# A change to a kernel

A Trainium2 kernel in raw Bass. Each change is traced through the code before it is run; then its result is given, and at the end why.

## The inputs

The reference program's inputs, by name, type and shape:

~~~text
dense_ctx: float32 [2048, 16]
ids: int32 [2048, 32]
tbl_0: float32 [125000, 32]
tbl_1: float32 [1000, 32]
tbl_2: float32 [1000, 32]
tbl_3: float32 [12500, 32]
tbl_4: float32 [1000, 32]
tbl_5: float32 [1000, 32]
tbl_6: float32 [1250, 32]
tbl_7: float32 [1250, 32]
tbl_8: float32 [1250, 32]
tbl_9: float32 [125000, 32]
tbl_10: float32 [12500, 32]
tbl_11: float32 [125000, 32]
tbl_12: float32 [12500, 32]
tbl_13: float32 [12500, 32]
tbl_14: float32 [1250, 32]
tbl_15: float32 [1250, 32]
tbl_16: float32 [1000, 32]
tbl_17: float32 [125000, 32]
tbl_18: float32 [125000, 32]
tbl_19: float32 [12500, 32]
tbl_20: float32 [1250, 32]
tbl_21: float32 [1250, 32]
tbl_22: float32 [1000, 32]
tbl_23: float32 [1250, 32]
tbl_24: float32 [125000, 32]
tbl_25: float32 [125000, 32]
tbl_26: float32 [12500, 32]
tbl_27: float32 [1250, 32]
tbl_28: float32 [1000, 32]
tbl_29: float32 [1250, 32]
tbl_30: float32 [1000, 32]
tbl_31: float32 [1000, 32]
W_top1: float32 [145, 512]
b_top1: float32 [512]
W_top2: float32 [512, 256]
b_top2: float32 [256]
W_top3: float32 [256, 1]
L0_rec_W0: float32 [128, 1024]
L0_rec_b0: float32 [128]
L0_rec_W1: float32 [128, 2048]
L0_rec_b1: float32 [128]
L0_rec_W2: float32 [1, 2048]
L0_rec_b2: float32 [1]
~~~

## The kernel

This version passes the check below. Parts that the changes do not touch are left out, as marked.

~~~python
import concourse.bass as bass
from concourse import mybir
from contextlib import ExitStack
def build(nc, dense_ctx, ids, tables, W_top1, b_top1, W_top2, b_top2, W_top3,
          W0, b0, W1, b1, W2, b2, out):
    f32 = mybir.dt.float32
    f32r = mybir.dt.float32r
    i32 = mybir.dt.int32
    ALU = mybir.AluOpType
    ACT = mybir.ActivationFunctionType
    AX = mybir.AxisListType
    BATCH, F = ids.shape
    D = tables[0].shape[1]
    ND = dense_ctx.shape[1]
    O = W0.shape[0]
    H = O // 2
    P = 128
    NBLK = BATCH // P
    DS = 8
    SPB = D // DS
    NSUP = NBLK * SPB
    W = DS * P
    HW = W // 2
    QW = W // 4
    OFF = (0, 0, F // 2, F // 2)
    FAR = (3, 7, 11, 15)
    NX, NH = 4, 4
    TURN = 4
# ... lines 29 to 31 left out
    L0 = [0, None, 1, 2, 3]
    N0, N1 = len(L0), len(L1)
    STEP = N1 + N0
    PLAIN, CUT = 0, 1
    CUTS = (1, 3, 6, 9, 12, 15)
    FOLD = N1 + L0.index(None)
    KIND = [CUT if p in CUTS or p == FOLD else PLAIN for p in range(STEP)]
    RING = [4, 4]
    NRAW = 2
    assert all(SPB * KIND.count(k) % RING[k] == 0 for k in (PLAIN, CUT))
    assert SPB * KIND.count(CUT) % NRAW == 0
    GRP = 2
    PE_IN, DVE_IN, HI_IN = 4, 6, 6
    AFTER = {PE_IN: [0], PE_IN + 1: [1]}
    def runs(n, f):
        start = 0
        for p in range(1, n + 1):
            if p == n or any(b != a + 1 for a, b in zip(f(p - 1), f(p))):
                yield start, p - start
                start = p
    def x_row(i, p):
        b, r = divmod(p, 32)
        return (r + OFF[b] + (FAR[b] if i is None else i)) % F
    def PIECES(t):
        k = TURN * t
        return [(0, k, P - 16), (P - 16, P - 16 + k, 16 - k), (P - k, 0, k)]
    NPIECES = 3 * (NH - 1)
    NARR = 1 + 3 + sum(1 for i in L0 if i is not None for b in range(4) for _ in
                       runs(32, lambda r: (x_row(i, 32 * b + r), x_row(None, 32 * b + r)))) \
        + sum(1 for i, t in L1 for _ in runs(P, lambda p: (x_row(i, p), (p + TURN * t) % H)))
    ctx = ExitStack()
    with ctx:
        def sb(name, shape, dt=f32):
            return ctx.enter_context(nc.sbuf_tensor(name, shape, dt))
        def ps(name, shape):
            return ctx.enter_context(nc.psum_tensor(name, shape, f32))
        def sem(name):
            return ctx.enter_context(nc.semaphore(name))
# ... lines 70 to 74 left out
        dense_work = sb("dense_work", [P, 32])
        xs = sb("xs", [P, 2, NX, W])
        y_arr = sb("y_arr", [P, W])
        xm = sb("xm", [P, W])
        xq = sb("xq", [P, 4, QW])
        hs = sb("hs", [P, 2, NH, W])
        plain = sb("plain", [P, RING[PLAIN], W])
        raw = sb("raw", [P, NRAW, W])
        high = sb("high", [P, RING[CUT], W], f32r)
        low = sb("low", [P, RING[CUT], W], f32r)
# ... lines 85 to 89 left out
        acc2 = sb("acc2", [P, QW])
        zs = sb("zs", [P, BATCH])
        zsx = sb("zsx", [64, BATCH])
        NPL, NCU = KIND.count(PLAIN), KIND.count(CUT)
        w_plain = sb("w_plain", [P, NPL, O])
        w_high = sb("w_high", [P, NCU, O], f32r)
        w_low = sb("w_low", [P, NCU, O], f32r)
        w2q = sb("w2q", [P, 2, P])
        wt1a = sb("wt1a", [P, T1])
        wt1b = sb("wt1b", [64, T1])
        wt2 = sb("wt2", [P, M1, T2])
# ... lines 101 to 104 left out
        bt1 = sb("bt1", [P, M1])
        bt2 = sb("bt2", [P, M2])
        ident = sb("ident", [P, P])
        sel4 = sb("sel4", [P, 4])
        stage = hs[:, :, :, :].rearrange("p a b c -> p (a b c)")
        w0s = stage[:, 0:F * F]
        w1s = stage[:, F * F:F * F + H * F]
        w1p = stage[:, F * F + H * F:F * F + 2 * H * F]
        w0p = stage[:, F * F + 2 * H * F:F * F + 2 * H * F + N0 * P]
        h1 = stage[:, 0:M1 * HW].rearrange("p (m c) -> p m c", m=M1)
        h2 = stage[:, M1 * HW:(M1 + M2) * HW].rearrange("p (m c) -> p m c", m=M2)
        y_xm = [(y_arr[:, :], xm[:, :]), (hs[:, 1, NH - 2, :], hs[:, 1, NH - 1, :])]
        y = stage[0:1, (M1 + M2) * HW:(M1 + M2) * HW + BATCH]
        Z0 = ps("Z0", [P, W])
        Z1 = ps("Z1", [P, W])
        TP = ps("TP", [P, 2 * HW])
        G = ps("G", [P, HW])
        S = ps("S", [P, HW])
# ... lines 123 to 126 left out
        const_ready = sem("const_ready")
        ident_ready = sem("ident_ready")
        cleared = sem("cleared")
        pool_step = sem("pool_step")
        gathered = sem("gathered")
        pool_held = sem("pool_held")
        sp_held = sem("sp_held")
        e_ready = sem("e_ready")
        w_arranged = sem("w_arranged")
        w_turned = sem("w_turned")
        w_cut = sem("w_cut")
        w_ready = sem("w_ready")
# ... lines 139 to 144 left out
        low_done = sem("low_done")
# ... lines 146 to 148 left out
        y_in = [sem("y_in0"), sem("y_in1")]
# ... lines 150 to 168 left out
        y_out = sem("y_out")
        def count(kind, n, s, last, p):
            return n * (SPB * KIND.count(kind)) + fixed(kind, s, last, p)
        def fixed(kind, s, last, p):
            l0 = KIND[N1:].count(kind)
            return 2 * l0 + s * KIND.count(kind) + KIND[:p].count(kind) \
                - (l0 if last and s == SPB - 1 else 0)
        def window(s, last, into):
            yield from ((s, p) for p in range(into, STEP if more(s, last) else N1))
            if not (last and s == SPB - 1):
                yield from ((s + 1, p) for p in range(into))
        def more(s, last):
            return not (last and s + 2 >= SPB)
        def arrangement(sup):
            src = e_gather[:, :].rearrange("p (f d) -> p d f", d=D)[:, sup * DS:(sup + 1) * DS, :]
            dst = e_work[:, sup * DS:(sup + 1) * DS, :].rearrange("p d (h b r) -> p d h b r", h=2, b=2)
            for half, first, to, n in ((0, 0, 0, F), (1, F // 2, 0, F // 2), (1, 0, F // 2, F // 2)):
                yield (dst[:, :, half, :, to:to + n],
                       src[:, :, first:first + n].unsqueeze(2).to_broadcast([P, DS, 2, n]))
        block = ctx.enter_context(nc.Block())
        @block.sync
        def _(sp):
            sp.dma_start(ids_all[:, :].rearrange("p (n f) -> p n f", f=F),
                         ids.rearrange("(n p) f -> p n f", p=P)).then_inc(ids_in, 16)
            sp.dma_start(dense_all[:, :].rearrange("p (n f) -> p n f", f=ND),
                         dense_ctx.rearrange("(n p) f -> p n f", p=P)).then_inc(dense_in, 16)
            sp.dma_start(w0s, W0).then_inc(w_in, 16)
            sp.dma_start(w1s[0:H, :], W1[H:O, :]).then_inc(w_in, 16)
            sp.dma_start(w1s[H:O, :], W1[0:H, :]).then_inc(w_in, 16)
# ... lines 198 to 222 left out
            def wait(semaphore, value):
                sp.wait_ge(semaphore, value)
                sp.sem_inc(sp_held, 1)
            def spread_y(slot, m, used, y_dst, xm_dst):
                x0 = xs[:, slot, 0, :]
                wait(t_evac, m * GRP + GRP)
                used()
                for b in range(4):
                    src = 64 * (b // 2) + FAR[b]
                    sp.dma_start(y_dst[32 * b:32 * b + 32, :], x0[src:src + 32, :]).then_inc(y_in[slot], 16)
                for half in range(2):
                    sp.dma_start(xm_dst[64 * half:64 * half + 64, :],
                                 x0[64 - 64 * half:128 - 64 * half, :]).then_inc(y_in[slot], 16)
            def spread_x(slot, m, used):
                wait(t_evac, m * GRP + GRP)
                for i in range(1, NX):
                    used(i)
                    for b in range(4):
                        src = 64 * (b // 2) + i
                        sp.dma_start(xs[32 * b:32 * b + 32, slot, i, :],
                                     xs[src:src + 32, slot, 0, :]).then_inc(x_in[slot][i], 16)
            def spread_h(slot, m):
                wait(h_ready, m * 2 + 2)
                for t in range(1, NH):
                    for dst, src, n in PIECES(t):
                        sp.dma_start(hs[dst:dst + n, slot, t, :], hs[src:src + n, slot, 0, :])\
                            .then_inc(h_in[slot], 16)
            spread_y(0, 0, lambda: None, *y_xm[0])
            spread_x(0, 0, lambda i: None)
# ... lines 252 to 255 left out
            def one_block(n, last):
                for s in range(SPB):
                    if not more(s, last):
                        continue
                    def products(p):
                        wait(plain_done, count(PLAIN, n, s, last, p))
                        wait(raw_done, count(CUT, n, s, last, p))
                    spread_y(s % 2, n * SPB + (s + 2), lambda: products(0), *y_xm[0])
                    spread_x(s % 2, n * SPB + (s + 2), lambda i: products(NH * (i + 1)))
                    spread_h(s % 2, n * SPB + (s + 2))
# ... lines 266 to 271 left out
        NSMALL = (12 + 6) * 16
        READY = 3 * SPB + 1
        @block.gpsimd
        def _(pool):
            pool.sem_inc(r_free, 1)
            def held():
                pool.sem_inc(pool_held, 1)
            def gather(m, fields):
                held()
                for f in fields:
                    nc.gpsimd.indirect_dma_start(
                        e_gather[:, f * D:(f + 1) * D], None, tables[f],
                        bass.IndirectOffsetOnAxis(ids_cur[:, f:f + 1], 0)).then_inc(gathered, 16)
                pool.wait_ge(gathered, m * (16 * F) + 16 * (fields[-1] + 1))
# ... lines 286 to 297 left out
            def arrange(m):
                for sup in range(SPB):
                    for dst, src in arrangement(sup):
                        nc.gpsimd.tensor_copy(dst, src).then_inc(e_ready, 1)
                nc.gpsimd.tensor_copy(dense_work[:, 0:ND], dense_all[:, bass.ds(m * ND, ND)])\
                    .then_inc(e_ready, 1)
                pool.wait_ge(e_ready, m * READY + READY)
            def fetch_ids(m, at):
                nc.gpsimd.tensor_copy(ids_cur[:, :], ids_all[:, bass.ds(m * F, F)])\
                    .then_inc(pool_step, 1)
                at += 1
                pool.wait_ge(pool_step, at)
                return at
# ... lines 311 to 313 left out
            BEGUN = at
            lo, hi = slice(0, H), slice(H, O)
            def add_direct(rows, count, slot, m, s):
                dst, src = zs[rows, bass.ds(m * P, P)], dsum[rows, slot, :]
                held()
                if s == 0:
                    nc.gpsimd.tensor_copy(dst, src).then_inc(count, 1)
                else:
                    nc.gpsimd.tensor_tensor(dst, dst, src, ALU.add).then_inc(count, 1)
                pool.wait_ge(count, m * SPB + (s + 1))
            def add_both(n, s, last):
                pool.wait_ge(summed, n * SPB + (s + 3))
                add_direct(lo, zs_low, s % 2, n, s)
                if more(s, last):
                    add_direct(hi, zs_high, s % 2, n + (s + 2) // SPB, (s + 2) % SPB)
            def add_layer2(n, s):
# ... lines 330 to 338 left out
                if s == SPB - 1:
                    held()
                    nc.gpsimd.tensor_tensor(zsx[rows, bass.ds(n * P, P)], acc2[rows, 0:P],
                                            acc2[rows, P:2 * P], ALU.add).then_inc(zs_ready, 1)
                    pool.wait_ge(zs_ready, n + 1)
            BLOCK = 1
            SPREAD = {1: range(0, 8), 2: range(8, 20), 3: range(20, F)}
            def one_block(n, at, copy, fetch, last):
                for s in range(SPB):
                    if s == 1 and copy:
                        pool.wait_ge(t_done, n * (SPB * GRP) + SPB * GRP)
                        held()
                        arrange(n + 1)
                    if s == 1 and fetch:
                        at = fetch_ids(n + 2, at)
                    if fetch and s in SPREAD:
                        gather(n + 2, SPREAD[s])
                    add_both(n, s, last)
                    add_layer2(n, s)
                return at
# ... lines 359 to 364 left out
            one_block(NBLK - 1, at, False, False, True)
        @block.scalar
        def _(act):
            def evac_t(slot, q, gi, n_dense):
                act.wait_ge(t_done, gi + (q + 1))
                if q == 0 and n_dense is not None:
                    nc.scalar.activation(zsx[0:ND, bass.ds(n_dense * P, P)],
                                         S[32:32 + ND, QW:QW + P], ACT.Copy).then_inc(dense_ready, 1)
                for c in range(2):
                    rows = slice(32 * (2 * q + c), 32 * (2 * q + c) + 32)
                    nc.scalar.activation(xq[rows, slot, :],
                                         TP[rows, q * HW + c * QW:q * HW + (c + 1) * QW], ACT.Copy)
                half = slice(q * HW, (q + 1) * HW)
                nc.scalar.activation(xs[:, slot % 2, 0, half], TP[:, half], ACT.Copy)\
                    .then_inc(t_evac, 1)
            def evac_z0(slot, g, tiles, sums):
                act.wait_ge(used[KIND[-1]], tiles + RING[KIND[-1]])
                for part in range(2):
                    nc.scalar.activation(hs[part * H:(part + 1) * H, slot, 0, :], Z0[0:H, :], ACT.Relu,
                                         bias=b0c[0:H, :]).then_inc(h_ready, 1)
                if sums is not None:
                    act.wait_ge(summed, sums)
                nc.scalar.activation(direct[H:O, :], Z0[H:O, :], ACT.Relu,
                                     bias=b0c[H:O, :]).then_inc(d0_ready, 1)
            def high_part(n_before, fix):
                act.wait_ge(raw_done, n_before + (fix + 1))
                act.wait_ge(used[CUT], n_before + (fix + 1))
                nc.scalar.activation(high[:, fix % RING[CUT], :], raw[:, fix % NRAW, :], ACT.Copy)\
                    .then_inc(high_done, 1)
            def high_parts(n, last, tiles):
                for s, p in tiles:
                    if KIND[p] == CUT:
                        high_part(n * (SPB * KIND.count(CUT)), fixed(CUT, s, last, p))
            act.sem_inc(z1h_ready, 1)
            act.wait_ge(dense_in, 16)
            act.wait_ge(const_ready, 3)
            nc.scalar.activation(dense_work[:, 0:ND], dense_all[:, 0:ND], ACT.Copy).then_inc(e_ready, 1)
            act.wait_ge(small_in, NSMALL)
            act.wait_ge(cleared, 6)
            l0 = [KIND[N1:].count(k) for k in (PLAIN, CUT)]
            for g in range(2):
                for q in range(GRP):
                    evac_t(g, q, g * GRP, 0 if g == 0 else None)
            for g in range(2):
                for c in range(l0[CUT]):
                    high_part(0, g * l0[CUT] + c)
                evac_z0(g, g, (g + 1) * l0[KIND[-1]], 1 if g else None)
            high_parts(0, False, [(0, p) for p in range(HI_IN)])
            def one_block(n, last):
                for s in range(SPB):
                    g = n * SPB + s
                    tiles = list(window(s, last, HI_IN))
                    lead = HI_IN - PE_IN
                    for p in range(PE_IN, N1):
                        if tiles and (more(s, last) or p + lead < N1):
                            high_parts(n, last, [tiles.pop(0)])
                        for q in AFTER.get(p, []) if more(s, last) else []:
                            if q == 0:
                                for kind, done in ((PLAIN, plain_done), (CUT, raw_done)):
                                    act.wait_ge(done, count(kind, n, s, last, NH))
                            evac_t((s + 2) % 4, q, n * (SPB * GRP) + (s + 2) * GRP,
                                   n + 1 if s + 2 == SPB else None)
                    act.wait_ge(used[KIND[N1 - 1]],
                                count(KIND[N1 - 1], n, s, last, N1) + RING[KIND[N1 - 1]])
                    act.wait_ge(summed, n * SPB + (s + 2))
                    nc.scalar.activation(direct[0:H, :], Z1[0:H, :], ACT.Relu,
                                         bias=b1c[0:H, :]).then_inc(d1_ready, 1)
                    for half in range(2):
                        last_half = nc.scalar.activation(
                            z1h[half * H:(half + 1) * H, :], Z1[H:O, half * HW:(half + 1) * HW],
                            ACT.Relu, bias=b1c[H:O, :])
                    last_half.then_inc(z1h_ready, 1)
                    high_parts(n, last, tiles[:-lead] if more(s, last) else [])
                    if more(s, last):
                        evac_z0(s % 2, n * SPB + (s + 2), count(KIND[-1], n, s, last, STEP),
                                n * SPB + (s + 2))
                        tiles = tiles[-lead:]
                    high_parts(n, last, tiles)
                    act.wait_ge(s_done, g + 1)
                    act.wait_ge(r_free, g + 1)
                    nc.scalar.activation(r2[32:36, :], S[0:4, 0:QW], ACT.Relu,
                                         bias=b2c[:, :]).then_inc(r_ready, 1)
# ... lines 447 to 449 left out
            with act.Fori(0, BATCH // HW) as c:
# ... lines 451 to 459 left out
                act.wait_ge(top3_done, c + 1)
                nc.scalar.activation(y[:, bass.ds(c * HW, HW)], G[0:1, :], ACT.Copy).then_inc(y_ready, 1)
        @block.vector
        def _(dve):
            nc.vector.memset(zsx[:, :], 0.0).then_inc(cleared, 1)
            nc.vector.memset(sel4[:, :], 0.0).then_inc(cleared, 1)
            dve.wait_ge(cleared, 2)
            for q in range(4):
                nc.vector.memset(sel4[32 * q:32 * q + 32, q:q + 1], 1.0).then_inc(cleared, 1)
            dve.wait_ge(w_in, 3 * 16)
            narranged = 0
            nc.vector.memset(w0p, 0.0).then_inc(w_arranged, 1)
            dve.wait_ge(w_arranged, 1)
            narranged += 1
            def diagonal(w, a, b, n):
                at = a * F + b
                return w[:, at:at + (F + 1) * (n - 1) + 1:F + 1]
            for t, i in enumerate(L0):
                if i is None:
                    pieces = [(32 * b, F // 2, 0, F // 2) for b in range(3)]
                else:
                    pieces = [(p, n, x_row(i, p), x_row(None, p)) for b in range(4) for p, n in
                              ((32 * b + p, n) for p, n in
                               runs(32, lambda r: (x_row(i, 32 * b + r), x_row(None, 32 * b + r))))]
                for p, n, a, b in pieces:
                    dst = w0p[:, t * P + p:t * P + p + n]
                    if a == b:
                        nc.vector.tensor_copy(dst, diagonal(w0s, a, b, n)).then_inc(w_arranged, 1)
                    else:
                        nc.vector.tensor_tensor(dst, diagonal(w0s, a, b, n), diagonal(w0s, b, a, n),
                                                ALU.add).then_inc(w_arranged, 1)
            for tile, (i, t) in enumerate(L1):
                for p, n in runs(P, lambda p: (x_row(i, p), (p + TURN * t) % H)):
                    nc.vector.tensor_copy(w1p[:, tile * P + p:tile * P + p + n],
                                          diagonal(w1s, (p + TURN * t) % H, x_row(i, p), n))\
                        .then_inc(w_arranged, 1)
            dve.wait_ge(w_turned, 2)
            turned = [(Z1, TP)[p // 8][:, p % 8 * O:(p % 8 + 1) * O] for p in range(N1)] \
                + [Z0[:, t * O:(t + 1) * O] for t in range(N0)]
            at = [0, 0]
            parts = []
            for kind, src in zip(KIND, turned):
                if kind == PLAIN:
                    nc.vector.tensor_copy(w_plain[:, at[PLAIN], :], src).then_inc(w_ready, 1)
                else:
                    nc.vector.tensor_copy(w_high[:, at[CUT], :], src).then_inc(w_cut, 1)
                    parts.append(src)
                at[kind] += 1
            dve.wait_ge(w_cut, NCU)
            for k, src in enumerate(parts):
                nc.vector.tensor_tensor(w_low[:, k, :], src, w_high[:, k, :].bitcast(f32),
                                        ALU.subtract).then_inc(w_ready, 1)
            dve.wait_ge(w_ready, NPL + NCU)
            fold = KIND[:FOLD].count(CUT)
            nc.vector.tensor_copy(w_high[32:64, fold, :], w_low[32:64, fold, :].bitcast(f32))\
                .then_inc(w_ready, 1)
            dve.wait_ge(gathered, 16 * F)
            dve.wait_ge(e_ready, 1)
            for sup in range(SPB):
                for dst, src in arrangement(sup):
                    nc.vector.tensor_copy(dst, src).then_inc(e_ready, 1)
            waiting = []
            def low_part():
                for n_before, fix, fold in waiting:
                    dve.wait_ge(high_done, n_before + (fix + 1))
                    rows = slice(64, P) if fold else slice(0, P)
                    part = high[rows, fix % RING[CUT], :]
                    dst = part if fold else low[:, fix % RING[CUT], :]
                    nc.vector.tensor_tensor(dst, raw[rows, fix % NRAW, :], part.bitcast(f32),
                                            ALU.subtract).then_inc(low_done, 1)
                waiting.clear()
            def product(kind, n_before, fix, in0, in1, fold=False):
                if kind == PLAIN:
                    dve.wait_ge(used[PLAIN], n_before + (fix + 1))
                    nc.vector.tensor_tensor(plain[:, fix % RING[PLAIN], :], in0, in1, ALU.mult)\
                        .then_inc(plain_done, 1)
                    low_part()
                else:
                    nc.vector.tensor_tensor(raw[:, fix % NRAW, :], in0, in1, ALU.mult)\
                        .then_inc(raw_done, 1)
                    low_part()
                    waiting.append((n_before, fix, fold))
            def layer0(slot, t, n_before, fix, nth, y, xm):
                i = L0[t]
                if t == 0:
                    dve.wait_ge(y_in[slot], nth * (16 * 6) + 16 * 6)
                elif i is not None:
                    dve.wait_ge(x_in[slot][i], nth * (16 * 4) + 16 * 4)
                product(KIND[N1 + t], n_before, fix, xs[:, slot, i or 0, :],
                        xm if i is None else y, i is None)
            def sum_direct(rows, slot):
                nc.vector.tensor_reduce(dsum[rows, slot, :],
                                        direct[rows, :].rearrange("p (d b) -> p b d", b=P),
                                        AX.X, ALU.add).then_inc(summed, 1)
            def tiles_of(n, last, tiles):
                for s, p in tiles:
                    n_before, fix = n * (SPB * KIND.count(KIND[p])), fixed(KIND[p], s, last, p)
                    if p >= N1:
                        layer0(s % 2, p - N1, n_before, fix,
                               n * (SPB // 2) + (s + 2) // 2, *y_xm[0])
                        continue
                    if p == 0:
                        per = 16 * NPIECES
                        dve.wait_ge(h_in[s % 2], n * (per * SPB // 2) + per * (s // 2 + 1))
                    i, t = L1[p]
                    product(KIND[p], n_before, fix, xs[:, s % 2, i, :], hs[:, s % 2, t, :])
            for g in range(2):
                for t in range(N0):
                    kind = KIND[N1 + t]
                    layer0(g, t, 0, g * KIND[N1:].count(kind) + KIND[N1:N1 + t].count(kind), 0, *y_xm[g])
            dve.wait_ge(d0_ready, 1)
            sum_direct(slice(H, O), 0)
            tiles_of(0, False, [(0, p) for p in range(DVE_IN)])
            low_part()
            dve.wait_ge(d0_ready, 2)
            sum_direct(slice(H, O), 1)
            def one_block(n, last):
                for s in range(SPB):
                    tiles_of(n, last, window(s, last, DVE_IN))
                    low_part()
                    dve.wait_ge(g_done, n * SPB + (s + 1))
                    nc.vector.tensor_tensor(v2[:, :], G[:, 0:QW], xq[:, s, :], ALU.mult)\
                        .then_inc(v_done, 1)
                    dve.wait_ge(d1_ready, n * SPB + (s + 1))
                    if more(s, last):
                        dve.wait_ge(d0_ready, n * SPB + (s + 3))
                        dve.wait_ge(zs_high, n * SPB + (s + 1))
                        sum_direct(slice(0, O), s % 2)
                    else:
                        dve.wait_ge(zs_low, n * SPB + (s - 1))
                        sum_direct(slice(0, H), s % 2)
            with dve.Fori(0, NBLK - 1) as n:
# ... lines 592 to 594 left out
        def _(pe):
            for kind in (PLAIN, CUT):
                pe.sem_inc(used[kind], RING[kind])
            pe.wait_ge(ident_ready, 1)
            pe.wait_ge(w_arranged, NARR)
            for t in range(N0):
                last = nc.tensor.transpose(Z0[:, t * O:(t + 1) * O], w0p[:, t * P:(t + 1) * P],
                                           ident[:, :])
            last.then_inc(w_turned, 1)
# ... lines 604 to 608 left out
            def turn(s, q):
                if s == 0 and q == 0:
                    nc.tensor.matmul(S[32:64, QW:QW + P], dense_work[:, :], ident[:, :],
                                     start=True, stop=True)
                for e in range(4):
                    last = nc.tensor.transpose(TP[:, q * HW + e * P:q * HW + (e + 1) * P],
                                               e_work[:, DS * s + 4 * q + e, :], ident[:, :])
                last.then_inc(t_done, 1)
            def tile(n_before, fix, p):
                Z, first, end = (Z1, 0, N1) if p < N1 else (Z0, N1, STEP)
                kind = KIND[p]
                w = KIND[:p].count(kind)
                slot = fix % RING[kind]
                if kind == PLAIN:
                    passes = [(w_plain, plain, plain_done)]
                elif p == FOLD:
                    passes = [(w_high, high, low_done)]
                else:
                    passes = [(w_high, high, high_done), (w_low, high, None), (w_high, low, low_done)]
                for k, (wt, features, done) in enumerate(passes):
                    if done is not None:
                        pe.wait_ge(done, n_before + (fix + 1))
                    for b in range(2):
                        cols = slice(b * HW, (b + 1) * HW)
                        last = nc.tensor.matmul(Z[:, cols], wt[:, w, :], features[:, slot, cols],
                                                start=(p == first and k == 0),
                                                stop=(p == end - 1 and k == len(passes) - 1))
                last.then_inc(used[kind], 1)
            pe.wait_ge(w_ready, NPL + NCU + 1)
            for g in range(2):
                pe.wait_ge(e_ready, 1 + 3 * (g + 1))
                for q in range(GRP):
                    if g:
                        pe.wait_ge(t_evac, q + 1)
                    turn(g, q)
            pe.wait_ge(small_in, NSMALL)
            pe.wait_ge(cleared, 6)
            for g in range(2):
                if g:
                    pe.wait_ge(d0_ready, g)
                for t in range(N0):
                    kind = KIND[N1 + t]
                    tile(0, g * KIND[N1:].count(kind) + KIND[N1:N1 + t].count(kind), N1 + t)
            def layer2_products(n, s):
                pe.wait_ge(z1h_ready, n * SPB + (s + 2))
                for c in range(2):
                    last = nc.tensor.matmul(G[:, 0:QW], w2q[:, c, :], z1h[:, c * QW:(c + 1) * QW],
                                            start=(c == 0), stop=(c == 1))
                last.then_inc(g_done, 1)
            def tile_of(n, s, last, p):
                if p == 0:
                    pe.wait_ge(z1h_ready, n * SPB + (s + 1))
                if p == N1:
                    pe.wait_ge(d0_ready, n * SPB + (s + 2))
                tile(n * (SPB * KIND.count(KIND[p])), fixed(KIND[p], s, last, p), p)
            for p in range(PE_IN):
                tile_of(0, 0, False, p)
            def one_block(n, last):
                for s in range(SPB):
                    after = (s, N1 + 1) if more(s, last) else (s + 1, 1)
                    for here, p in window(s, last, PE_IN):
                        tile_of(n, here, last, p)
                        for q in AFTER.get(p, []) if here == s and more(s, last) else []:
                            if q == 0 and s + 2 == SPB:
                                pe.wait_ge(e_ready, n * READY + 2 * READY)
                            pe.wait_ge(t_evac, n * (SPB * GRP) + (s + 1) * GRP + (q + 1))
                            turn((s + 2) % SPB, q)
                        if (here, p) == after:
                            layer2_products(n, s)
                    if last and s == SPB - 1:
                        layer2_products(n, s)
                    pe.wait_ge(v_done, n * SPB + (s + 1))
                    nc.tensor.matmul(S[0:4, 0:QW], sel4[:, :], v2[:, :], start=True, stop=True)\
                        .then_inc(s_done, 1)
            with pe.Fori(0, NBLK - 1) as n:
                one_block(n, False)
            one_block(NBLK - 1, True)
            pe.wait_ge(z1h_ready, NSUP + 1)
            with pe.Fori(0, BATCH // HW) as c:
                per = HW // P
                pe.wait_ge(zs_ready, c * per + per)
                pe.wait_ge(zs_low, c * (per * SPB) + per * SPB)
                pe.wait_ge(zs_high, c * (per * SPB) + per * SPB)
                pe.wait_ge(dense_ready, c * per + per)
                for m in range(M1):
                    dst = (Z0, Z1)[m // 2][:, m % 2 * HW:(m % 2 + 1) * HW]
                    nc.tensor.matmul(dst, wt1a[:, m * P:(m + 1) * P], zs[:, bass.ds(c * HW, HW)],
                                     start=True, stop=False)
                    nc.tensor.matmul(dst, wt1b[:, m * P:(m + 1) * P], zsx[:, bass.ds(c * HW, HW)],
                                     start=False, stop=True).then_inc(top1_done, 1)
                for k in range(M1):
                    pe.wait_ge(h1_ready, c * M1 + (k + 1))
# ... lines 701 to 710 left out
_INS = (["dense_ctx", "ids"] + [f"tbl_{f}" for f in range(32)]
        + ["W_top1", "b_top1", "W_top2", "b_top2", "W_top3"]
        + [f"L0_rec_{w}" for w in ("W0", "b0", "W1", "b1", "W2", "b2")])
def kernel(**inputs):
# ... lines 715 to 720 left out
    for name in _INS:
        a = _np.ascontiguousarray(inputs[name])
        arrays[f"in_{name}"] = a
        aps[name] = nc.dram_tensor(f"in_{name}", a.shape, _mybir.dt.from_np(a.dtype), kind="ExternalInput").ap()
    batch = inputs["ids"].shape[0]
    out = nc.dram_tensor("out_y", (batch, 1), _mybir.dt.float32, kind="ExternalOutput").ap()
# ... lines 727 to 731 left out
~~~

## The check

Each version is built for the chip and then run in the instruction-level simulator with its race detector on. The run must end, and the outputs must be finite and agree with the reference within bounds. A version can fail by a data race, a semaphore race, a deadlock, NaN or inf, wrong values, a read of memory that it has not written, or a refusal by the build. The simulator fills memory that was never written with NaN and refuses most reads of bytes that still belong to an earlier tile.

## Change 1, to the kernel above

~~~diff
--- before.py
+++ after.py
@@ -33,7 +33,7 @@
     N0, N1 = len(L0), len(L1)
     STEP = N1 + N0
     PLAIN, CUT = 0, 1
-    CUTS = (1, 3, 6, 9, 12, 15)
+    CUTS = (1, 3, 6, 9, 11, 13, 15)
     FOLD = N1 + L0.index(None)
     KIND = [CUT if p in CUTS or p == FOLD else PLAIN for p in range(STEP)]
     RING = [4, 4]
@@ -41,6 +41,7 @@
     assert all(SPB * KIND.count(k) % RING[k] == 0 for k in (PLAIN, CUT))
     assert SPB * KIND.count(CUT) % NRAW == 0
     GRP = 2
+    LOW_AFTER = 2
     PE_IN, DVE_IN, HI_IN = 4, 6, 6
     AFTER = {PE_IN: [0], PE_IN + 1: [1]}
     def runs(n, f):
@@ -56,7 +57,7 @@
         k = TURN * t
         return [(0, k, P - 16), (P - 16, P - 16 + k, 16 - k), (P - k, 0, k)]
     NPIECES = 3 * (NH - 1)
-    NARR = 1 + 3 + sum(1 for i in L0 if i is not None for b in range(4) for _ in
+    NARR = 1 + 6 + sum(1 for i in L0 if i is not None for b in range(4) for _ in
                        runs(32, lambda r: (x_row(i, 32 * b + r), x_row(None, 32 * b + r)))) \
         + sum(1 for i, t in L1 for _ in runs(P, lambda p: (x_row(i, p), (p + TURN * t) % H)))
     ctx = ExitStack()
@@ -75,7 +76,8 @@
         dense_work = sb("dense_work", [P, 32])
         xs = sb("xs", [P, 2, NX, W])
         y_arr = sb("y_arr", [P, W])
-        xm = sb("xm", [P, W])
+        xh = sb("xh", [P, HW])
+        xm = sb("xm", [P, HW])
         xq = sb("xq", [P, 4, QW])
         hs = sb("hs", [P, 2, NH, W])
         plain = sb("plain", [P, RING[PLAIN], W])
@@ -90,10 +92,11 @@
         acc2 = sb("acc2", [P, QW])
         zs = sb("zs", [P, BATCH])
         zsx = sb("zsx", [64, BATCH])
-        NPL, NCU = KIND.count(PLAIN), KIND.count(CUT)
+        NPL, NCU = KIND.count(PLAIN), KIND.count(CUT) - 1
         w_plain = sb("w_plain", [P, NPL, O])
         w_high = sb("w_high", [P, NCU, O], f32r)
         w_low = sb("w_low", [P, NCU, O], f32r)
+        w_fold = sb("w_fold", [P, 2, O], f32r)
         w2q = sb("w2q", [P, 2, P])
         wt1a = sb("wt1a", [P, T1])
         wt1b = sb("wt1b", [64, T1])
@@ -105,15 +108,19 @@
         bt1 = sb("bt1", [P, M1])
         bt2 = sb("bt2", [P, M2])
         ident = sb("ident", [P, P])
+        low_rows = sb("low_rows", [P, 1])
         sel4 = sb("sel4", [P, 4])
         stage = hs[:, :, :, :].rearrange("p a b c -> p (a b c)")
         w0s = stage[:, 0:F * F]
         w1s = stage[:, F * F:F * F + H * F]
         w1p = stage[:, F * F + H * F:F * F + 2 * H * F]
-        w0p = stage[:, F * F + 2 * H * F:F * F + 2 * H * F + N0 * P]
+        w0p = stage[:, F * F + 2 * H * F:F * F + 2 * H * F + (N0 + 1) * P]
+        fold_at = F * F + 2 * H * F + (N0 + 1) * P
+        wf, wf_high, wf_low = (stage[:, fold_at + k * 16:fold_at + k * 16 + 16] for k in range(3))
         h1 = stage[:, 0:M1 * HW].rearrange("p (m c) -> p m c", m=M1)
         h2 = stage[:, M1 * HW:(M1 + M2) * HW].rearrange("p (m c) -> p m c", m=M2)
-        y_xm = [(y_arr[:, :], xm[:, :]), (hs[:, 1, NH - 2, :], hs[:, 1, NH - 1, :])]
+        y_xm = [(y_arr[:, :], xm[:, :]), (hs[:, 1, NH - 2, :], hs[:, 1, NH - 1, 0:HW])]
+        x_halves = [xh[:, :], hs[:, 1, NH - 1, HW:W]]
         y = stage[0:1, (M1 + M2) * HW:(M1 + M2) * HW + BATCH]
         Z0 = ps("Z0", [P, W])
         Z1 = ps("Z1", [P, W])
@@ -127,6 +134,8 @@
         const_ready = sem("const_ready")
         ident_ready = sem("ident_ready")
         cleared = sem("cleared")
+        masked = sem("masked")
+        wf_step = sem("wf_step")
         pool_step = sem("pool_step")
         gathered = sem("gathered")
         pool_held = sem("pool_held")
@@ -185,6 +194,8 @@
             for half, first, to, n in ((0, 0, 0, F), (1, F // 2, 0, F // 2), (1, 0, F // 2, F // 2)):
                 yield (dst[:, :, half, :, to:to + n],
                        src[:, :, first:first + n].unsqueeze(2).to_broadcast([P, DS, 2, n]))
+        def columns(p):
+            return slice(0, HW) if p == FOLD else slice(0, W)
         block = ctx.enter_context(nc.Block())
         @block.sync
         def _(sp):
@@ -232,7 +243,8 @@
                     sp.dma_start(y_dst[32 * b:32 * b + 32, :], x0[src:src + 32, :]).then_inc(y_in[slot], 16)
                 for half in range(2):
                     sp.dma_start(xm_dst[64 * half:64 * half + 64, :],
-                                 x0[64 - 64 * half:128 - 64 * half, :]).then_inc(y_in[slot], 16)
+                                 x0[64 - 64 * half:128 - 64 * half, half * HW:(half + 1) * HW])\
+                        .then_inc(y_in[slot], 16)
             def spread_x(slot, m, used):
                 wait(t_evac, m * GRP + GRP)
                 for i in range(1, NX):
@@ -365,7 +377,7 @@
             one_block(NBLK - 1, at, False, False, True)
         @block.scalar
         def _(act):
-            def evac_t(slot, q, gi, n_dense):
+            def evac_t(slot, q, gi, n_dense, xh_dst):
                 act.wait_ge(t_done, gi + (q + 1))
                 if q == 0 and n_dense is not None:
                     nc.scalar.activation(zsx[0:ND, bass.ds(n_dense * P, P)],
@@ -375,6 +387,8 @@
                     nc.scalar.activation(xq[rows, slot, :],
                                          TP[rows, q * HW + c * QW:q * HW + (c + 1) * QW], ACT.Copy)
                 half = slice(q * HW, (q + 1) * HW)
+                rows = slice(64 * q, 64 * q + 64)
+                nc.scalar.activation(xh_dst[rows, :], TP[rows, half], ACT.Copy)
                 nc.scalar.activation(xs[:, slot % 2, 0, half], TP[:, half], ACT.Copy)\
                     .then_inc(t_evac, 1)
             def evac_z0(slot, g, tiles, sums):
@@ -386,15 +400,15 @@
                     act.wait_ge(summed, sums)
                 nc.scalar.activation(direct[H:O, :], Z0[H:O, :], ACT.Relu,
                                      bias=b0c[H:O, :]).then_inc(d0_ready, 1)
-            def high_part(n_before, fix):
+            def high_part(n_before, fix, cols):
                 act.wait_ge(raw_done, n_before + (fix + 1))
                 act.wait_ge(used[CUT], n_before + (fix + 1))
-                nc.scalar.activation(high[:, fix % RING[CUT], :], raw[:, fix % NRAW, :], ACT.Copy)\
+                nc.scalar.activation(high[:, fix % RING[CUT], cols], raw[:, fix % NRAW, cols], ACT.Copy)\
                     .then_inc(high_done, 1)
             def high_parts(n, last, tiles):
                 for s, p in tiles:
                     if KIND[p] == CUT:
-                        high_part(n * (SPB * KIND.count(CUT)), fixed(CUT, s, last, p))
+                        high_part(n * (SPB * KIND.count(CUT)), fixed(CUT, s, last, p), columns(p))
             act.sem_inc(z1h_ready, 1)
             act.wait_ge(dense_in, 16)
             act.wait_ge(const_ready, 3)
@@ -404,10 +418,10 @@
             l0 = [KIND[N1:].count(k) for k in (PLAIN, CUT)]
             for g in range(2):
                 for q in range(GRP):
-                    evac_t(g, q, g * GRP, 0 if g == 0 else None)
+                    evac_t(g, q, g * GRP, 0 if g == 0 else None, x_halves[g])
             for g in range(2):
-                for c in range(l0[CUT]):
-                    high_part(0, g * l0[CUT] + c)
+                for c, p in enumerate(p for p in range(N1, STEP) if KIND[p] == CUT):
+                    high_part(0, g * l0[CUT] + c, columns(p))
                 evac_z0(g, g, (g + 1) * l0[KIND[-1]], 1 if g else None)
             high_parts(0, False, [(0, p) for p in range(HI_IN)])
             def one_block(n, last):
@@ -423,7 +437,7 @@
                                 for kind, done in ((PLAIN, plain_done), (CUT, raw_done)):
                                     act.wait_ge(done, count(kind, n, s, last, NH))
                             evac_t((s + 2) % 4, q, n * (SPB * GRP) + (s + 2) * GRP,
-                                   n + 1 if s + 2 == SPB else None)
+                                   n + 1 if s + 2 == SPB else None, x_halves[0])
                     act.wait_ge(used[KIND[N1 - 1]],
                                 count(KIND[N1 - 1], n, s, last, N1) + RING[KIND[N1 - 1]])
                     act.wait_ge(summed, n * SPB + (s + 2))
@@ -466,6 +480,10 @@
             dve.wait_ge(cleared, 2)
             for q in range(4):
                 nc.vector.memset(sel4[32 * q:32 * q + 32, q:q + 1], 1.0).then_inc(cleared, 1)
+            nc.vector.memset(low_rows[:, :], 0.0).then_inc(masked, 1)
+            dve.wait_ge(masked, 1)
+            for half in range(2):
+                nc.vector.memset(low_rows[64 * half + 32:64 * half + 64, :], 1.0).then_inc(masked, 1)
             dve.wait_ge(w_in, 3 * 16)
             narranged = 0
             nc.vector.memset(w0p, 0.0).then_inc(w_arranged, 1)
@@ -476,11 +494,22 @@
                 return w[:, at:at + (F + 1) * (n - 1) + 1:F + 1]
             for t, i in enumerate(L0):
                 if i is None:
-                    pieces = [(32 * b, F // 2, 0, F // 2) for b in range(3)]
-                else:
-                    pieces = [(p, n, x_row(i, p), x_row(None, p)) for b in range(4) for p, n in
-                              ((32 * b + p, n) for p, n in
-                               runs(32, lambda r: (x_row(i, 32 * b + r), x_row(None, 32 * b + r))))]
+                    nc.vector.tensor_tensor(wf, diagonal(w0s, 0, F // 2, 16), diagonal(w0s, F // 2, 0, 16),
+                                            ALU.add).then_inc(wf_step, 1)
+                    dve.wait_ge(wf_step, 1)
+                    nc.vector.tensor_copy(wf_high.bitcast(f32r), wf).then_inc(wf_step, 1)
+                    dve.wait_ge(wf_step, 2)
+                    nc.vector.tensor_tensor(wf_low, wf, wf_high, ALU.subtract).then_inc(wf_step, 1)
+                    dve.wait_ge(wf_step, 3)
+                    for half in range(2):
+                        for k, (part, sign) in enumerate(((wf_high, -1.0), (wf_low, -1.0), (wf_high, 1.0))):
+                            at = (t + half * (N0 - t)) * P + 64 * half + 16 * k
+                            nc.vector.tensor_scalar(w0p[:, at:at + 16], part, sign, None, ALU.mult)\
+                                .then_inc(w_arranged, 1)
+                    continue
+                pieces = [(p, n, x_row(i, p), x_row(None, p)) for b in range(4) for p, n in
+                          ((32 * b + p, n) for p, n in
+                           runs(32, lambda r: (x_row(i, 32 * b + r), x_row(None, 32 * b + r))))]
                 for p, n, a, b in pieces:
                     dst = w0p[:, t * P + p:t * P + p + n]
                     if a == b:
@@ -498,7 +527,9 @@
                 + [Z0[:, t * O:(t + 1) * O] for t in range(N0)]
             at = [0, 0]
             parts = []
-            for kind, src in zip(KIND, turned):
+            for p, (kind, src) in enumerate(zip(KIND, turned)):
+                if p == FOLD:
+                    continue
                 if kind == PLAIN:
                     nc.vector.tensor_copy(w_plain[:, at[PLAIN], :], src).then_inc(w_ready, 1)
                 else:
@@ -509,44 +540,52 @@
             for k, src in enumerate(parts):
                 nc.vector.tensor_tensor(w_low[:, k, :], src, w_high[:, k, :].bitcast(f32),
                                         ALU.subtract).then_inc(w_ready, 1)
-            dve.wait_ge(w_ready, NPL + NCU)
-            fold = KIND[:FOLD].count(CUT)
-            nc.vector.tensor_copy(w_high[32:64, fold, :], w_low[32:64, fold, :].bitcast(f32))\
-                .then_inc(w_ready, 1)
+            for half, t in enumerate((FOLD - N1, N0)):
+                nc.vector.tensor_copy(w_fold[:, half, :], Z0[:, t * O:(t + 1) * O]).then_inc(w_ready, 1)
             dve.wait_ge(gathered, 16 * F)
             dve.wait_ge(e_ready, 1)
             for sup in range(SPB):
                 for dst, src in arrangement(sup):
                     nc.vector.tensor_copy(dst, src).then_inc(e_ready, 1)
             waiting = []
-            def low_part():
-                for n_before, fix, fold in waiting:
+            def low_parts(after=0):
+                while waiting and waiting[0][3] >= after:
+                    n_before, fix, fold, _ = waiting.pop(0)
                     dve.wait_ge(high_done, n_before + (fix + 1))
-                    rows = slice(64, P) if fold else slice(0, P)
-                    part = high[rows, fix % RING[CUT], :]
-                    dst = part if fold else low[:, fix % RING[CUT], :]
-                    nc.vector.tensor_tensor(dst, raw[rows, fix % NRAW, :], part.bitcast(f32),
-                                            ALU.subtract).then_inc(low_done, 1)
-                waiting.clear()
+                    raw_part, high_part = raw[:, fix % NRAW, :], high[:, fix % RING[CUT], :].bitcast(f32)
+                    dst = low[:, fix % RING[CUT], :]
+                    if fold:
+                        nc.vector.scalar_tensor_tensor(
+                            dst[:, 0:HW], raw_part[:, 0:HW], low_rows[:, 0:1], high_part[:, 0:HW],
+                            ALU.mult, ALU.subtract).then_inc(low_done, 1)
+                    else:
+                        nc.vector.tensor_tensor(dst, raw_part, high_part, ALU.subtract)\
+                            .then_inc(low_done, 1)
             def product(kind, n_before, fix, in0, in1, fold=False):
                 if kind == PLAIN:
                     dve.wait_ge(used[PLAIN], n_before + (fix + 1))
                     nc.vector.tensor_tensor(plain[:, fix % RING[PLAIN], :], in0, in1, ALU.mult)\
                         .then_inc(plain_done, 1)
-                    low_part()
                 else:
-                    nc.vector.tensor_tensor(raw[:, fix % NRAW, :], in0, in1, ALU.mult)\
+                    if fix >= NRAW:
+                        dve.wait_ge(low_done, n_before + (fix - NRAW + 1))
+                    cols = slice(0, HW) if fold else slice(0, W)
+                    nc.vector.tensor_tensor(raw[:, fix % NRAW, cols], in0, in1, ALU.mult)\
                         .then_inc(raw_done, 1)
-                    low_part()
-                    waiting.append((n_before, fix, fold))
-            def layer0(slot, t, n_before, fix, nth, y, xm):
+                waiting[:] = [(*w[:3], w[3] + 1) for w in waiting]
+                low_parts(LOW_AFTER)
+                if kind == CUT:
+                    waiting.append((n_before, fix, fold, 0))
+            def layer0(slot, t, n_before, fix, nth, y, xm, xh):
                 i = L0[t]
                 if t == 0:
                     dve.wait_ge(y_in[slot], nth * (16 * 6) + 16 * 6)
                 elif i is not None:
                     dve.wait_ge(x_in[slot][i], nth * (16 * 4) + 16 * 4)
-                product(KIND[N1 + t], n_before, fix, xs[:, slot, i or 0, :],
-                        xm if i is None else y, i is None)
+                if i is None:
+                    product(KIND[N1 + t], n_before, fix, xh, xm, True)
+                else:
+                    product(KIND[N1 + t], n_before, fix, xs[:, slot, i, :], y)
             def sum_direct(rows, slot):
                 nc.vector.tensor_reduce(dsum[rows, slot, :],
                                         direct[rows, :].rearrange("p (d b) -> p b d", b=P),
@@ -556,7 +595,7 @@
                     n_before, fix = n * (SPB * KIND.count(KIND[p])), fixed(KIND[p], s, last, p)
                     if p >= N1:
                         layer0(s % 2, p - N1, n_before, fix,
-                               n * (SPB // 2) + (s + 2) // 2, *y_xm[0])
+                               n * (SPB // 2) + (s + 2) // 2, *y_xm[0], x_halves[0])
                         continue
                     if p == 0:
                         per = 16 * NPIECES
@@ -566,20 +605,21 @@
             for g in range(2):
                 for t in range(N0):
                     kind = KIND[N1 + t]
-                    layer0(g, t, 0, g * KIND[N1:].count(kind) + KIND[N1:N1 + t].count(kind), 0, *y_xm[g])
+                    layer0(g, t, 0, g * KIND[N1:].count(kind) + KIND[N1:N1 + t].count(kind), 0, *y_xm[g],
+                           x_halves[g])
             dve.wait_ge(d0_ready, 1)
             sum_direct(slice(H, O), 0)
             tiles_of(0, False, [(0, p) for p in range(DVE_IN)])
-            low_part()
+            low_parts()
             dve.wait_ge(d0_ready, 2)
             sum_direct(slice(H, O), 1)
             def one_block(n, last):
                 for s in range(SPB):
                     tiles_of(n, last, window(s, last, DVE_IN))
-                    low_part()
                     dve.wait_ge(g_done, n * SPB + (s + 1))
                     nc.vector.tensor_tensor(v2[:, :], G[:, 0:QW], xq[:, s, :], ALU.mult)\
                         .then_inc(v_done, 1)
+                    low_parts()
                     dve.wait_ge(d1_ready, n * SPB + (s + 1))
                     if more(s, last):
                         dve.wait_ge(d0_ready, n * SPB + (s + 3))
@@ -597,7 +637,7 @@
                 pe.sem_inc(used[kind], RING[kind])
             pe.wait_ge(ident_ready, 1)
             pe.wait_ge(w_arranged, NARR)
-            for t in range(N0):
+            for t in range(N0 + 1):
                 last = nc.tensor.transpose(Z0[:, t * O:(t + 1) * O], w0p[:, t * P:(t + 1) * P],
                                            ident[:, :])
             last.then_inc(w_turned, 1)
@@ -617,24 +657,26 @@
             def tile(n_before, fix, p):
                 Z, first, end = (Z1, 0, N1) if p < N1 else (Z0, N1, STEP)
                 kind = KIND[p]
-                w = KIND[:p].count(kind)
                 slot = fix % RING[kind]
-                if kind == PLAIN:
+                if p == FOLD:
+                    passes = [(None, low, low_done)]
+                elif kind == PLAIN:
                     passes = [(w_plain, plain, plain_done)]
-                elif p == FOLD:
-                    passes = [(w_high, high, low_done)]
                 else:
                     passes = [(w_high, high, high_done), (w_low, high, None), (w_high, low, low_done)]
+                w = sum(1 for q in range(p) if KIND[q] == kind and q != FOLD)
                 for k, (wt, features, done) in enumerate(passes):
                     if done is not None:
                         pe.wait_ge(done, n_before + (fix + 1))
                     for b in range(2):
                         cols = slice(b * HW, (b + 1) * HW)
-                        last = nc.tensor.matmul(Z[:, cols], wt[:, w, :], features[:, slot, cols],
+                        weights = w_fold[:, b, :] if p == FOLD else wt[:, w, :]
+                        last = nc.tensor.matmul(Z[:, cols], weights,
+                                                features[:, slot, slice(0, HW) if p == FOLD else cols],
                                                 start=(p == first and k == 0),
                                                 stop=(p == end - 1 and k == len(passes) - 1))
                 last.then_inc(used[kind], 1)
-            pe.wait_ge(w_ready, NPL + NCU + 1)
+            pe.wait_ge(w_ready, NPL + NCU + 2)
             for g in range(2):
                 pe.wait_ge(e_ready, 1 + 3 * (g + 1))
                 for q in range(GRP):
@@ -665,7 +707,7 @@
                 tile_of(0, 0, False, p)
             def one_block(n, last):
                 for s in range(SPB):
-                    after = (s, N1 + 1) if more(s, last) else (s + 1, 1)
+                    after = (s, N1 + 2) if more(s, last) else (s + 1, 1)
                     for here, p in window(s, last, PE_IN):
                         tile_of(n, here, last, p)
                         for q in AFTER.get(p, []) if here == s and more(s, last) else []:
~~~

### Trace

**Step 1. The diff, hunk by hunk.**
- `CUTS` gains 11 and 13 and loses 12. `LOW_AFTER = 2` is new.
- `NARR` counts 6 fold writes where it counted 3.
- `xh` is new and `xm` is halved to `[P, HW]`. `w_fold`, `low_rows`, `wf`, `wf_high` and `wf_low` are new. `NCU` excludes the fold.
- `w0p` grows by one tile. `x_halves` names `xh` and a part of `hs`.
- `masked` and `wf_step` are new semaphores, and `columns(p)` is a new helper.
- SP: the `xm` DMAs move half the columns.
- ACT: `evac_t` also writes `xh_dst`, and `high_part` takes columns.
- DVE: mask memsets, fold weights and `w_fold` copies are added. `low_part` becomes the delayed `low_parts`, CUT products wait on `low_done`, and the end-of-step flush moves behind the `g_done` wait.
- PE: six transposes, fold weights per half, a new `w_ready` target, and `after` at `N1 + 2`.

**Step 2. Counts.** `turned` takes eight tiles each from Z1 and TP, and NX·NH = 16, so N1 = 16, N0 = 5, STEP = 21 and FOLD = 17. The four `xq` slots indexed by `s` give SPB = 4. CUT holds 1, 3, 6, 9, 11, 13, 15, 17, eight in all, and PLAIN holds 13. 32 % 4, 52 % 4 and 32 % 2 are all 0, so the asserts hold. NCU = 7, and the `w_cut` copies skip the fold, so seven arrive. `w_ready` receives 13 + 7 + 2, the target of PE. `w_arranged` gets the memset plus 2 × 3 fold writes, which is `1 + 6`.

**Step 3. Staging space.** `w0p` starts at 1024 + 4096 = 5120 and ends at 5888. The three `wf` pieces end at 5936. The second y begins at 4096 + 2048 = 6144, and the second `xh` occupies 7680 to 8192. Nothing overlaps. The sixth transpose lands in Z0 at 640:768, inside bank 1. SBUF growth is about half a KiB per partition (`w_fold` adds 1024 B, `w_plain` loses 512 B, `xh` balances `xm`), too small to sum with declarations left out.

**Step 4. Are the fold's values right?** `xh` rows 0–63 hold x rows 0–63 of half 0, and `xm` rows 0–63 hold x rows 64–127 of half 0. Rows 64–127 do the same for half 1. Rows 0–15, 16–31 and 32–47 therefore all hold the products of fields a and 16 + a. The mask makes rows 0–31 of `low` equal to −high and rows 32–63 equal to raw − high. The weights −wf_high, −wf_low, +wf_high then give wf_high·high + wf_low·high + wf_high·low. Other rows have zero weight from the memset and finite features. `w_fold[:, b, :]` is paired with column half b. The arithmetic is right.

**Step 5. Is `low_rows` complete when read?** `masked` reaches 3 but is waited on only at 1. The later `dve.wait_ge(w_arranged, 1)` follows the w0p memset, which DVE issues after the mask memsets. The Trainium skill's PSUM page says the VectorE queue is strict FIFO, and that engine-attached updates fire on completion. The wait on that later memset therefore stands between the mask writes and any read of them. The `wf` chain waits `wf_step` 1, 2, 3 between its dependent operations.

**Step 6. Can `xh` be overwritten too soon?** ACT's q = 0 evacuation waits `raw_done` at `count(CUT, n, s, last, NH)`. At n = 0, s = 0 that is 2 + 0 + 2 = 4, which includes both initial folds. In a middle phase it includes the fold of phase s − 1. The reader waits `y_in` at t = 0, and `spread_y` starts only after both `t_evac` increments, each attached after the `xh` write. For q = 1 the TP read starts at partition 64 and writes the same rows. PE refills that TP half only after `t_evac`. These accesses are ordered.

**Step 7. Does the new `low_done` wait block inside a run of products?** A CUT product waits for the low part of fix − 2. A low part is issued two products after its own product. The closest CUTs are two apart, as in 9, 11, 13, 15, 17, so fix − 2 lies at least four products back and its low part has already been issued. For plain products, the ring waits on a tile four plain products back, which lies before any CUT still pending. The initial folds have fix 0 and 1 and skip the wait. No cycle arises here.

**Step 8. What is pending when the moved flush is reached?** The code is now:
`tiles_of(n, last, window(s, last, DVE_IN))`, then `dve.wait_ge(g_done, n * SPB + (s + 1))`, then v2, then `low_parts()`.

In an ordinary phase the window is p = 6..20, then 0..5 of s + 1. Its last CUT is 3. Product 4 ages it to 1 and product 5 ages it to 2, so it is issued and nothing stays pending. For the last block at s = 2, `more` is false; the window is 6..15, then 0..5, and ends the same way.

For the last block at s = 3, `more(3, True)` is false and no next step exists, so the window is 6..15. Product 13 is appended with age 0; product 14 makes it 1; product 15 makes it 2 and its low part is issued. Tile 15 is then appended with age 0 by `waiting.append((n_before, fix, fold, 0))`. No later product ages it. The low part of tile 15 is still pending when DVE reaches the `g_done` wait.

**Step 9. Can PE raise `g_done` without that low part?** For last, s = 3, the PE window is p = 4..15. Tile 15 has the passes `(w_high, high, high_done)`, `(w_low, high, None)`, `(w_high, low, low_done)`, so PE waits on `low_done` for tile 15. `after` is (4, 1), which this window never reaches. The only call is `if last and s == SPB - 1: layer2_products(n, s)`, behind the whole window. The wait value is n·4 + 4, which needs exactly this fourth increment in the block, since every `layer2_products` call increments `g_done` once.

A second dependency agrees: `layer2_products` waits `z1h_ready`, and ACT produces z1h only after `used[KIND[N1 - 1]]` counts tile 15. DVE waits for PE, and PE waits for the low part that DVE issues only after its wait. No other engine increments `low_done` in the printed lines. The removed `low_part()` before the `g_done` wait had closed this case.

**Step 10. Remaining places.** `after = (s, N1 + 2)` puts layer 2 behind tile 18, past the fold at 17. In ordinary phases the fold's low part is issued after product 19, before the DVE wait. High-part columns match the product's columns. `add_layer2` is partly left out and is not needed for the finding.

**Step 11. Forecast.** Operands, counts and memory ordering close in the printed lines. The cycle between DVE's `g_done` wait and PE's `low_done` wait at the final step of the final block is certain on every schedule. The run should reach the end of the last block and then hang.

Verdict before the run: it deadlocks (chance of passing: 3 in 100).

### Result

The version deadlocked.

~~~text
DeadlockException: Deadlock detected!
simulate(): machine quiescent with 23 timeline(s) still parked — deadlock:
  Core 0: DVE waits for PE, PE waits for DVE.
  The program has branches, so an instruction said to be still to come may never run.
  Core 0: DVE is stuck at I-2694 (TensorTensor, kernel.py:620): g_done (Sem144) is 63 and must be >= 64. PE I-3863 (Matmult, kernel.py:697) would add 1, but comes 3 instructions after I-3859, where PE is stuck.
  Core 0: PE is stuck at I-3859 (Matmult, kernel.py:674): low_done (Sem124) is 511 and must be >= 512. DVE I-2696 (TensorTensor, kernel.py:562) would add 1, but comes 1 instruction after I-2694, where DVE is stuck.
  Core 0: PL is stuck at I-1101 (EventSemaphore, just before kernel.py:334): s
~~~

## Trying a fix

Steps 8 and 9 found this. The message agrees: with SPB = 4 and NBLK = 16, DVE's `g_done` at 63 of 64 is the last step, and PE's `low_done` at 511 of 512 is tile 15's low part, issued by line 562 only after DVE's wait.

~~~diff
--- before.py
+++ after.py
@@ -617,8 +617,8 @@
                 for s in range(SPB):
                     tiles_of(n, last, window(s, last, DVE_IN))
+                    low_parts()
                     dve.wait_ge(g_done, n * SPB + (s + 1))
                     nc.vector.tensor_tensor(v2[:, :], G[:, 0:QW], xq[:, s, :], ALU.mult)\
                         .then_inc(v_done, 1)
-                    low_parts()
                     dve.wait_ge(d1_ready, n * SPB + (s + 1))
                     if more(s, last):
~~~

Tile 15's low part is issued before DVE waits on `g_done`; it needs only `high_done`, which ACT raises before it waits for `used`. PE can then finish tile 15 and the layer 2 products. In every other step nothing is pending at the flush, so the order there stays as it ran, and no count or space changes. The remaining risk is what the stall hid: the final sums, the top layers and the comparison of values. Chance of passing: 91 in 100.

The patched version passed the check.

The pass confirms that the cycle is gone and that no fault it hid shows in the simulator; the patched version was not run on a chip. The patch cures the fault and takes back only the flush's move. "before it waits for `used`" is false: `high_part` first waits on `used[CUT]`, here for the CUT tile four back. The wait for tile 15 comes later.

## Why change 1 failed

Each engine runs its stream in order, so an increment placed behind a wait in its own stream cannot help to meet that wait. The message shows this for both engines: each missing increment comes behind the instruction where its own engine is stuck. Before the change, the bare `low_part()` stood in front of the `g_done` wait and emptied `waiting` whatever its last entry was. A chip would hang too (not run).

The trace in hindsight. Steps 8 and 9 decided it, and they hold. Step 9 relies on the DVE call of the last block, whose line is left out; the reported DVE wait for 64 supports it. The patched version's pass supports the fold arithmetic of step 4, the `xh` ordering of step 6 and the product run of step 7 in the simulator only. No second fault was named.

To carry over. When a flush is moved behind a cross-engine wait in a delayed-issue scheme, trace what is still queued at that wait in every step, the last one included: none of it may be work that the awaited increment depends on.
